# A change to a kernel

A Trainium2 kernel in raw Bass. Each change is traced through the code before it is run; then its result is given, and at the end why.

## The inputs

The reference program's inputs, by name, type and shape:

~~~text
x: float32 [3125, 64]
src: int32 [53125]
dst: int32 [53125]
edge_type_8: int32 [53125]
edge_weight: float32 [53125]
L0_gnn_weight_r: float32 [8, 64, 64]
L1_gnn_W_attn: float32 [64, 128]
L1_gnn_b_attn: float32 [64]
L1_gnn_w_out: float32 [64]
L2_gnn_Wxz: float32 [3, 64, 64]
L2_gnn_bxz: float32 [64]
L2_gnn_Whz: float32 [3, 64, 64]
L2_gnn_bhz: float32 [64]
L2_gnn_Wxr: float32 [3, 64, 64]
L2_gnn_bxr: float32 [64]
L2_gnn_Whr: float32 [3, 64, 64]
L2_gnn_bhr: float32 [64]
L2_gnn_Wxh: float32 [3, 64, 64]
L2_gnn_bxh: float32 [64]
L2_gnn_Whh: float32 [3, 64, 64]
L2_gnn_bhh: float32 [64]
L3_gnn_weight: float32 [64, 64]
L3_gnn_bias: float32 [64]
~~~

## The kernel

This version passes the check below. Parts that the changes do not touch are left out, as marked.

~~~python
from contextlib import ExitStack
import concourse.bass as bass
from concourse import mybir
from concourse.alu_op_type import AluOpType as ALU
F32, I32, BF16, I16 = mybir.dt.float32, mybir.dt.int32, mybir.dt.bfloat16, mybir.dt.int16
ACT = mybir.ActivationFunctionType
AX = mybir.AxisListType
PE_ENGINE = mybir.EngineType.PE
def gnn_kernel(nc, ins, out):
    P = 128
    N, D = ins["x"].shape
    E = ins["src"].shape[0]
    R = ins["L0_gnn_weight_r"].shape[0]
    NB = -(-N // P)
    NFULL = N // P
    NREST = N - NFULL * P
    T = -(-E // P)
    H = 8
    IT = T // (2 * H)
    assert IT * 2 * H == T and N < NB * P
    TC = -(-T // P)
    TL = T - (TC - 1) * P
    EFULL = E // P
    EREST = E - EFULL * P
    BANK = 512
    D1 = D + 1
    PER_BANK = BANK // D1
    EB = -(-(N + T - 1) // P)
    EXT = EB * P
    NODES = NB * P
    CELLS = NODES * EXT
    DUMP = CELLS + (1 << 14)
    PAIRS = DUMP + T * P
    ZERO_STEPS = NB
    VB = N // P
    SLOTS = 4
    SPAN = 8
    SLOT = SPAN * BANK
    VG = 5
    VSLOTS = NB // VG
    assert VSLOTS * VG == NB and VB == NB - 1 and EB - VB == BANK // P and PAIRS < 1 << 24 and VB * P % BANK == 0
    MAIN = VB * P // BANK
    EARLY = 48
    EPS = 1e-5
    KEEP = 0.2
    GT = 4
    NG = -(-NB // GT)
    PAIRED = -(-NB // 2)
    TURNS = 2
    QUADS = P // 32
    SPANS = -(-EB // SPAN)
    SPAN_CELLS = SPAN * P
    REST_CELLS = EXT - (SPANS - 1) * SPAN_CELLS
    assert REST_CELLS == BANK and VB % SPAN == 0 and SPAN % 2 == 0 and GT * P == BANK
    STEPS = NG * SPANS
    ctx = ExitStack()
    with ctx:
        def sb(name, shape, dt=F32):
            return ctx.enter_context(nc.sbuf_tensor(name, shape, dt))
        def ps(name, shape, dt=F32):
            return ctx.enter_context(nc.psum_tensor(name, shape, dt))
        def sem(name):
            return ctx.enter_context(nc.semaphore(name))
        relation_rows = nc.dram_tensor("relation_rows", [NB * P, R * D], F32).ap()
        attention_rows = nc.dram_tensor("attention_rows", [NB * P, 2 * D], F32).ap()
        support_rows = nc.dram_tensor("support_rows", [NB * P, D], F32).ap()
        pairs_by_src = nc.dram_tensor("pairs_by_src", [PAIRS, 1], F32).ap()
        key_rows = nc.dram_tensor("key_rows", [TC * P, P], F32).ap()
        local_rows = nc.dram_tensor("local_rows", [TC * P, P], BF16).ap()
        def carve(mem, at, shape, dt=F32):
            n = 1
            for x in shape:
                n *= x
            words = n // 2 if dt in (BF16, I16) else n
            view = mem[:, at:at + words]
            view = view if dt == F32 else view.bitcast(dt)
            if len(shape) == 2:
                view = view.rearrange("p (a b) -> p a b", a=shape[0])
            return view, at + words
        big = sb("big", [P, T * D1])
        edge_rows = big[:, :].rearrange("p (t c) -> p t c", t=T)
        relation_stage, at = carve(big, 0, [NB, R * D])
        hT_pair, at = carve(big, at, [PAIRED * P])
# ... lines 84 to 128 left out
        idx_src = sb("idx_src", [P, T], I32)
        col_local = sb("col_local", [P, T])
        col_weight = sb("col_weight", [P, T])
        score = sb("score", [P, T])
# ... lines 133 to 135 left out
        ext_node_f = sb("ext_node_f", [P, EB - VB])
        weight_e = score
        same_flags = sb("same_flags", [P, TC * P + 1])
        same = same_flags[:, 0:TC * P]
# ... lines 140 to 164 left out
        iota_row = sb("iota_row", [P, NB + 1])
        iota_bf = sb("iota_bf", [P, 2 * P], BF16)
        iota_part = sb("iota_part", [P, NB])
        zeros = sb("zeros", [P, BANK], BF16)
# ... lines 169 to 179 left out
        X = sb("X", [P, NB, D])
# ... lines 181 to 200 left out
        HOT, ROW = H * (2 * P + P // 2 + 2 * NB), H * 2 * D
        RINGS = 2 * (HOT + ROW + 2 * H * D)
# ... lines 203 to 205 left out
        rows2 = [carve(row_ring[h], 0, [H, 2 * D])[0] for h in range(2)]
        rows = [rows2[h][:, :, 0:D1] for h in range(2)]
        msg = [carve(rings, RINGS - (h + 1) * H * D, [H, D])[0] for h in range(2)]
        rest = [carve(rings, RINGS - (h + 3) * H * D, [H, D])[0] for h in range(2)]
        onehot, onehot_lo, onehot_hi, hi_parts = [], [], [], []
        onehot_t, local_ring = [], []
        for h in range(2):
            at = 0
            view, at = carve(hot_ring[h], at, [H, 2 * P])
            onehot.append(view)
            for kept, shape in ((onehot_lo, [H, P]), (onehot_hi, [H, NB]), (hi_parts, [H, 3 * NB])):
                view, at = carve(hot_ring[h], at, shape, BF16)
# ... lines 218 to 274 left out
        FREED = 2 * IT + 2
# ... lines 276 to 280 left out
        dups_read = sem("dups_read")
        rows_copied = sem("rows_copied")
        sums_by_act = sem("sums_by_act")
        sums_by_dve = sem("sums_by_dve")
# ... lines 285 to 328 left out
        expo_ready = sem("expo_ready")
        weight_ready = sem("weight_ready")
        gates_ready = sem("gates_ready")
        gates_done = sem("gates_done")
        vec = sem("vec")
        out_stored = sem("out_stored")
        RAW_LOADS = 4 * 3 + 5
        CONSTS = 13
        PASS_SLOTS = VSLOTS + NB
        EXT_LOADS = EB - VB + 1
        block = ctx.enter_context(nc.Block())
        def nodes_of(i):
            if i == MAIN:
                return sums_t[:, MAIN * BANK:NODES]
            span = sums_t[:, i // 2 * SPAN_CELLS:(i // 2 + 1) * SPAN_CELLS]
            return span.rearrange("p (b q c) -> p q b c", q=QUADS, c=32)[:, i % 2 * 2:i % 2 * 2 + 2]
        def bank_cells(i):
            if i == MAIN:
                return banks[MAIN][:, 0:NODES - MAIN * BANK]
            return banks[i].rearrange("p (q b c) -> p q b c", q=QUADS // 2, c=32)
        def span_run(i):
            return (SPAN_CELLS if i % SPANS < SPANS - 1 else REST_CELLS) // QUADS
        def turned_rows_of(i):
            return min(16, NODES // 32 - i // SPANS * 16)
        def turned_here(i):
            uses = [n for n in range(2 * PASS_SLOTS + i + 1) if n % SLOTS == (2 * PASS_SLOTS + i) % SLOTS]
            return sum(16 if n < 2 * PASS_SLOTS else 16 * QUADS for n in uses)
        def blocks_of(table):
            return table.rearrange("(b p) c -> p b c", p=P)
        @block.sync
        def _(sp):
            def broadcast_local(key, here):
                with sp.Fori(0, IT) as it:
                    for h in range(2):
                        sp.wait_ge(slot_free[key], it * 2 + h + 1)
                        sp.dma_start(local_ring[h][:, :],
                                     local_rows[bass.ds(it * (2 * H) + h * H, H), :].rearrange("(a t) p -> a (t p)", a=1)
                                     .to_broadcast([P, H * P])).then_inc(here[h], 16)
            def keys_step(it):
                for h in range(2):
                    sp.wait_ge(keys_read, it * 2 + h + 1)
                    sp.dma_start(key_ring[h][:, :],
                                 key_rows[bass.ds(it * (2 * H) + h * H, H), :].rearrange("(a t) p -> a (t p)", a=1)
                                 .to_broadcast([P, H * P])).then_inc(keys_here[h], 16)
            def zero_step(it):
                nothing = zeros[:, :].bitcast(F32).unsqueeze(1).to_broadcast([P, EXT * NB // NB // (BANK // 2), BANK // 2])
                sp.dma_start(pairs_by_src[bass.ds(it * (P * EXT), P * EXT), :]
                             .rearrange("(p k c) x -> p k (c x)", p=P, c=BANK // 2), nothing).then_inc(zeroed, 16)
            def slot_free_for(n):
                done = n - SLOTS + 1
                if 0 < done <= 2 * PASS_SLOTS:
                    sp.wait_ge(slot_done, done)
                elif done > 0:
                    sp.wait_ge(cells_turned, done - 2 * PASS_SLOTS)
# ... lines 383 to 395 left out
            def load_to_turn(steps):
                cells = pairs_by_src[0:CELLS, :].rearrange("(s p c) x -> p s (c x)", p=32, c=EXT)
                for i in steps:
                    n = 2 * PASS_SLOTS + i
                    slot_free_for(n)
                    s0, run, first = i // SPANS * 16, span_run(i), i % SPANS * SPAN_CELLS
                    rows_ = turned_rows_of(i)
                    for q in range(QUADS):
                        sp.dma_start(slot_mem[q * 32:(q + 1) * 32, n % SLOTS, 0:rows_ * run].rearrange("p (s c) -> p s c", s=rows_),
                                     cells[:, s0:s0 + rows_, first + q * run:first + (q + 1) * run]
                                     ).then_inc(slot_here[n % SLOTS], 16)
# ... lines 407 to 493 left out
            sp.dma_start(out[NFULL * P:N, :], X[0:NREST, NFULL, :]).then_inc(out_stored, 16)
            sp.wait_ge(out_stored, 16 * (-(-NFULL // GT) + 1))
        @block.gpsimd
        def _(pool):
            last = TC - 1
            pool.memset(raw_dst[:, last, :], 1 << 14).then_inc(raw_cleared, 1)
            pool.memset(raw_src[:, last, :], NODES - 1).then_inc(raw_cleared, 1)
            pool.memset(raw_type[:, last, :], 0).then_inc(raw_cleared, 1)
            pool.memset(raw_weight[:, last, :], 0.0).then_inc(raw_cleared, 1)
            pool.memset(prev_last[:, :, :], -1).then_inc(raw_cleared, 1)
            pool.memset(X[:, NFULL, :], 0.0).then_inc(x_cleared, 1)
            pool.iota(ext_node[:, :], [[0, EB - VB]], base=VB * P, channel_multiplier=1).then_inc(ext_cleared, 1)
            pool.memset(ident[:, :], 0.0).then_inc(consts_ready, 1)
            pool.iota(iota_wide, [[1, 2 * P]], base=0, channel_multiplier=0,
                      allow_small_or_imprecise_dtypes=True).then_inc(consts_ready, 1)
            pool.iota(iota_part[:, :], [[P, NB]], base=0, channel_multiplier=1,
                      allow_small_or_imprecise_dtypes=True).then_inc(consts_ready, 1)
            pool.memset(zeros[:, :], 0.0).then_inc(consts_ready, 1)
            pool.iota(ext_col[:, :, 0], [[P, TC]], base=N - 1, channel_multiplier=1,
                      allow_small_or_imprecise_dtypes=True).then_inc(consts_ready, 1)
            pool.iota(lane_i[:, :], [[0, 4]], base=0, channel_multiplier=1).then_inc(consts_ready, 1)
            pool.iota(group_at[:, :], [[1, 4]], base=0, channel_multiplier=0).then_inc(consts_ready, 1)
            pool.iota(dump_at, [[P, T]], base=DUMP, channel_multiplier=1,
                      allow_small_or_imprecise_dtypes=True).then_inc(consts_ready, 1)
            pool.wait_ge(consts_ready, 8)
            pool.affine_select(out=ident[:, :], in_=ident[:, :], compare_op=ALU.not_equal, fill=1.0,
                               base=0, pattern=[[-1, P]], channel_multiplier=1).then_inc(consts_ready, 1)
            pool.tensor_copy(iota_row[:, :], iota_wide[:, 0:NB + 1]).then_inc(consts_ready, 1)
            pool.tensor_copy(iota_bf[:, :], iota_wide).then_inc(consts_ready, 1)
            pool.memset(attend_dst[:, NB, :], 0.0).then_inc(consts_ready, 1)
            pool.memset(same_flags[:, TC * P:TC * P + 1], 0.0).then_inc(consts_ready, 1)
            def gather(key, table, ring, width, stores, shares):
                pool.wait_ge(table_stored[key], 16 * stores)
                with pool.Fori(0, IT) as it:
                    for h in range(2):
                        pool.wait_ge(idx_copied[key], it * 2 + h + 1)
                        for u in range(H):
                            if u % (H // shares) == 0:
                                pool.wait_ge(rows_free[key], it * (2 * shares) + (h * shares + u * shares // H + 1))
                                pool.nop(nofuse=True)
                            pool.indirect_dma_start(
                                ring[h][:, u, 0:width], None, table,
                                bass.IndirectOffsetOnAxis(ap=idx_ring[h][:, u:u + 1], axis=0),
                            ).then_inc(gathered[key][h], 16)
            def scatter(first, end):
                for t in range(first, end):
                    done = scattered[t // H % 2]
                    if t % H == 0 and t >= 2 * H:
                        pool.wait_ge(done, 16 * H * (t // (2 * H)))
                    pool.indirect_dma_start(pairs_by_src, bass.IndirectOffsetOnAxis(ap=idx_by_src[:, t:t + 1], axis=0),
                                            pair_val[:, t:t + 1], None).then_inc(done, 16)
            pair_val = dup_val[:, 2 * H:]
            pool.wait_ge(ones_ready, 2)
            gather("rel", relation_rows.rearrange("n (r f) -> (n r) f", r=R), rows, D, 5, 2)
            pool.wait_ge(zeroed, 16 * ZERO_STEPS)
            pool.wait_ge(idx_ready, 1)
            scatter(0, EARLY)
            gather("att", attention_rows, rows2, 2 * D, 1, 1)
            scatter(EARLY, T)
            pool.wait_ge(nodes_turned, 2)
            for k in range(SPANS - 1):
                pool.iota(node_at[:, k * SPAN_CELLS:(k + 1) * SPAN_CELLS], [[32, QUADS], [P, SPAN], [1, 32]],
                          base=k * SPAN_CELLS, channel_multiplier=0).then_inc(node_at_ready, 1)
            pool.iota(node_at[:, VB * P:NODES], [[1, NODES - VB * P]], base=VB * P, channel_multiplier=0
                      ).then_inc(node_at_ready, 1)
            pool.wait_ge(table_stored["gcn"], 16)
            for j in range(EB - VB):
                pool.indirect_dma_start(support[:, VB + j, :], None, support_rows,
                                        bass.IndirectOffsetOnAxis(ap=ext_node[:, j:j + 1], axis=0)
                                        ).then_inc(support_here, 16)
        @block.scalar
        def _(act):
            def std(k):
                act.wait_ge(var_ready, k + 1)
                act.activation(stat[3][:, :, :], stat[2][:, :, :], ACT.Sqrt).then_inc(std_ready, 1)
            def take_turned(s, to):
                for g in range(NG):
                    n = s * NG + g
                    w = min(GT, NB - g * GT) * P
                    act.wait_ge(turned, n + 1)
                    act.activation(to[:, g * GT * P:g * GT * P + w], work[n % 2][0:D, 0:w], ACT.Copy
                                   ).then_inc(turn_taken, 1)
            def copy_indices(index, it, h, sem):
                act.activation(idx_ring[h][:, :], index[:, bass.ds(it * (2 * H) + h * H, H)], ACT.Copy).then_inc(sem, 1)
            def feed_relations():
                for h in range(2):
                    copy_indices(idx_rel, 0, h, idx_copied["rel"])
                with act.Fori(0, IT - 1) as it:
                    for h in range(2):
                        act.wait_ge(gathered["rel"][h], (it + 1) * (16 * H))
                        copy_indices(idx_rel, it + 1, h, idx_copied["rel"])
            def copy_rows():
                with act.Fori(0, IT) as it:
                    for h in range(2):
                        act.wait_ge(slot_free["agg"], it * 2 + h + 1)
                        act.activation(rows[h][:, :, :], edge_rows[:, bass.ds(it * (2 * H) + h * H, H), :], ACT.Copy
                                       ).then_inc(rows_copied, 1)
            def take_sums(key):
                act.wait_ge(slot_free[key], FREED)
                for i in range(0, MAIN + 1, 2):
                    w = min(BANK, NODES - i * BANK)
                    act.activation(sums_t[0:D1, i * BANK:i * BANK + w], banks[i][0:D1, 0:w], ACT.Copy).then_inc(sums_by_act, 1)
            def take_ext(k):
                act.wait_ge(slot_done, k * PASS_SLOTS + VSLOTS)
                act.activation(ext_t.rearrange("p (b q c) -> p q b c", q=QUADS, c=32),
                               banks[MAIN].rearrange("p (q b c) -> p q b c", q=QUADS, c=32), ACT.Copy).then_inc(ext_t_ready, 1)
            def take_extra(n, half):
                for g in range(NG):
                    w = min(GT, NB - g * GT) * P
                    act.wait_ge(extra_done, n + g + 1)
                    act.activation(h_stack[half * D:(half + 1) * D, g * GT * P:g * GT * P + w],
                                   work[3][half * D:(half + 1) * D, 0:w], ACT.Copy).then_inc(extra_taken, 1)
            def take_banks(k):
                for i in range(0, MAIN + 1, 2):
                    act.wait_ge(sums_done, k * (MAIN - 1) + (i + 1 if i < MAIN else 1))
                    act.activation(nodes_of(i), bank_cells(i), ACT.Copy).then_inc(bank_by_act, 1)
            std(0)
            for g in range(-(-PAIRED // GT)):
                w = min(GT, PAIRED - g * GT) * P
                act.wait_ge(pair_turned, g + 1)
                act.activation(hT_pair[:, g * GT * P:g * GT * P + w], work[g % 2][:, 0:w], ACT.Copy).then_inc(pair_taken, 1)
            for b in range(NB):
                act.wait_ge(mm_done[0], b + 1)
                act.activation(relation_stage[:, b, :], table_banks[b % len(table_banks)], ACT.Copy).then_inc(mm_taken[0], 1)
            act.wait_ge(prep_taken, 1)
            feed_relations()
            take_sums("rel")
            act.wait_ge(var_ready, 2)
            act.activation(stat[3][:, :, :], stat[2][:, :, :], ACT.Sqrt).then_inc(std_ready, 1)
            std(2)
            take_turned(0, hT_att)
            act.wait_ge(mm_taken[1], NG)
            for h in range(2):
                copy_indices(idx_src, 0, h, idx_copied["att"])
            act.wait_ge(idx_ready, 1)
            def attention_step(it, last):
                for h in range(2):
                    act.wait_ge(gathered["att"][h], (it + 1) * (16 * H))
                    if not last:
                        copy_indices(idx_src, it + 1, h, idx_copied["att"])
                    act.activation(edge_rows[:, bass.ds(it * (2 * H) + h * H, H), 0:D], rows2[h][:, :, D:2 * D],
                                   ACT.Copy).then_inc(rows_kept, 1)
                    act.wait_ge(bank_read, it * 2 + h + 3)
                    act.activation(msg[h][:, :, :], msg[h][:, :, :], ACT.Tanh).then_inc(tanh_ready, 1)
            with act.Fori(0, IT - 1) as it:
                attention_step(it, False)
            attention_step(IT - 1, True)
            act.wait_ge(expo_ready, 1)
            act.activation(weight_e[:, :], expo[:, :], ACT.Exp).then_inc(weight_ready, 1)
            act.wait_ge(ones_ready, 3)
            copy_rows()
            take_sums("agg")
            std(3)
            take_ext(0)
            take_extra(1, 0)
            take_banks(0)
            take_ext(1)
            take_extra(1 + NG + 1, 1)
            take_banks(1)
            act.wait_ge(gates_ready, 1)
            act.activation(T_rows, stage[:, :, 0:D], ACT.Sigmoid, scale=-1.0).then_inc(gates_done, 1)
            act.activation(Tx1, stage[:, :, D:2 * D], ACT.Tanh).then_inc(gates_done, 1)
            std(4)
            take_turned(1, h_stack[0:D])
            for g in range(NG):
                w = min(GT, NB - g * GT) * P
                act.wait_ge(cells_used, (g + 1) * SPANS)
                act.activation(sums_t[:, g * BANK:g * BANK + w], work[g % 2][:, 0:w], ACT.Copy).then_inc(bank_by_act, 1)
        @block.tensor
        def _(pe):
            def turn(s, src, ready):
                pe.wait_ge(h_ready, ready)
                for g in range(NG):
                    n = s * NG + g
                    if n >= 2:
                        pe.wait_ge(turn_taken, n - 1)
                    for b in range(g * GT, min((g + 1) * GT, NB)):
                        c = (b - g * GT) * P
                        t = pe.transpose(work[n % 2][0:D, c:c + P], src[:, b, :], ident[:, :])
                    t.then_inc(turned, 1)
            def clear(bank):
                return pe.matmul(bank, zeros[:, 0:P], zeros[:, :], start=True, stop=False, skip_group_check=True)
            def clear_sums(key, wait=None):
                if wait is not None:
                    pe.wait_ge(wait, 2)
                for i in range(MAIN + 1):
                    m = clear(banks[i])
                    if i >= MAIN - 1:
                        m.then_inc(slot_free[key], 1)
            def add_up(key):
                with pe.Fori(0, IT) as it:
                    for h in range(2):
                        _, at = nc.values_load_multi_w_load_instructions(
                            block_at[0:1, bass.ds(it * (2 * H) + h * H, H)], engines=[PE_ENGINE], min_val=0, max_val=NB - 1,
                            skip_runtime_bounds_check_because="a node's block, below NB")
                        pe.wait_ge(onehot_ready[key], it * 2 + h + 1)
                        if key == "rel":
                            pe.wait_ge(gathered[key][h], (it + 1) * (16 * H))
                        else:
                            pe.wait_ge(rows_copied, it * 2 + h + 1)
                        for u in range(H):
                            for w in range(2):
                                m = pe.matmul(node_sums[:, bass.ds(at[u] * P + w * P, P)], rows[h][:, u, :],
                                              onehot[h][:, u, w * P:(w + 1) * P],
                                              start=False, stop=False, skip_group_check=True)
                            if key == "rel":
                                if u % (H // 2) == H // 2 - 1:
                                    m.then_inc(rows_free[key], 1)
                                m = pe.matmul(degree_bank[:, degree_at:degree_at + 3 * NB], onehot_lo[h][:, u, :],
                                              hi_parts[h][:, u, :], start=False, stop=False, skip_group_check=True)
                        if key == "rel":
                            pe.wait_ge(dups_read, it * 2 + h + 2)
                            for u in range(H):
                                m = pe.matmul(dup_bank[:, u * 7:(u + 1) * 7], eq[h][:, u, :],
                                              dup_right[:, bass.ds(it * (2 * H) + (h * H + u), 1), :]
                                              .rearrange("p a c -> p (a c)"), start=True, stop=True, skip_group_check=True)
                        m.then_inc(slot_free[key], 1)
            def turn_nodes(k):
                pe.wait_ge(sums_by_act, (k + 1) * (MAIN // 2 + 1))
                pe.wait_ge(sums_by_dve, (k + 1) * (MAIN // 2))
                for b in range(NB):
                    c = b // PER_BANK * BANK + b % PER_BANK * D1
                    t = pe.matmul(acc[:, c:c + D1], sums_t[0:D1, b * P:(b + 1) * P], ident[0:D1, 0:D1],
                                  start=True, stop=True, skip_group_check=True)
                t.then_inc(nodes_turned, 1)
            def look_up(key):
                for h in range(2):
                    pe.matmul(work[2 + h][:, :], zeros[:, 0:P], zeros[:, :], start=True, stop=True
                              ).then_inc(slot_free[key], 1)
                with pe.Fori(0, IT) as it:
                    for h in range(2):
                        _, at = nc.values_load_multi_w_load_instructions(
                            block_at[0:1, bass.ds(it * (2 * H) + h * H, H)], engines=[PE_ENGINE],
                            min_val=0, max_val=NB - 1,
                            skip_runtime_bounds_check_because="a node's block, below NB")
                        pe.wait_ge(onehot_ready[key], it * 2 + h + 1)
                        pe.wait_ge(bank_read, it * 2 + h + 1)
                        for u in range(H):
                            there = (attend_dst[:, :, :].rearrange("p b c -> p (b c)")[:, bass.ds(at[u] * D, 2 * D)])
                            for w in range(2):
                                m = pe.matmul(work[2 + h][:, u * D:(u + 1) * D], onehot_t[h][:, w, u * P:(u + 1) * P],
                                              there[:, w * D:(w + 1) * D], start=(w == 0), stop=False, skip_group_check=True)
                        m.then_inc(slot_free[key], 1)
            def rows_times(bank, half, rows_, cells):
                w = cells.shape[-1]
                return pe.matmul(bank[half * D:(half + 1) * D, 0:w], rows_, cells, start=False, stop=False,
                                 skip_group_check=True)
# ... lines 741 to 788 left out
            def turn_extra(first, src, half, n, b):
                g = b - first
                if 0 <= g < NG:
                    pe.wait_ge(extra_taken, n + g)
                    for x in range(g * GT, min((g + 1) * GT, NB)):
                        c = (x - g * GT) * P
                        t = pe.matmul(work[3][half * D:(half + 1) * D, c:c + P], src[:, x, :], ident[:, :],
                                      start=True, stop=True, skip_group_check=True)
                    t.then_inc(extra_done, 1)
            def bank_kept(k, i):
                if i % 2 == 0:
                    pe.wait_ge(bank_by_act, k * (MAIN // 2 + 1) + i // 2 + 1)
                else:
                    pe.wait_ge(bank_by_dve, k * (MAIN // 2) + i // 2 + 1)
            def turn_sums(k):
                for i in range(MAIN + 1):
                    bank_kept(k, i)
                for b in range(NB):
                    t = pe.matmul(acc[:, b * D:(b + 1) * D], sums_t[:, b * P:(b + 1) * P], fold_ident[:, :],
                                  start=True, stop=True, skip_group_check=True)
                t.then_inc(sums_turned, 1)
# ... lines 810 to 897 left out
            def second_extra(b):
                turn_extra(6, Tx1, 1, 1 + NG + 1, b)
                g = b - 6 - NG
                if 0 <= g < NG:
                    pe.wait_ge(extra_taken, 1 + NG + 1 + NG + g)
                    for x in range(g * GT, min((g + 1) * GT, NB)):
                        c = (x - g * GT) * P
                        m = pe.matmul(work[3][:, c:c + 2 * D], h_stack[:, x * P:(x + 1) * P],
                                      w_stack[:, :, :].rearrange("d g f -> d (g f)"), start=True, stop=True,
                                      skip_group_check=True)
                    m.then_inc(extra_done, 1)
# ... lines 909 to 930 left out
            def use_cells(i):
                g, k = divmod(i, SPANS)
                w = turned_rows_of(i) * 32
                if k == 0 and g >= 2:
                    pe.wait_ge(bank_by_act, 2 * (MAIN // 2 + 1) + g - 1)
                if i == SPANS - 1:
                    pe.wait_ge(support_here, 16 * (EB - VB))
                pe.wait_ge(cells_turned, i + 1)
                for b in range(span_run(i) // 32):
                    cb = k * SPAN + b
                    m = pe.matmul(work[g % 2][cb % 2 * D:(cb % 2 + 1) * D, 0:w], support[:, cb, :],
                                  turned_cells[:, i % TURNS, b * w:(b + 1) * w], start=(cb < 2), stop=(cb >= EB - 2),
                                  skip_group_check=True)
                m.then_inc(cells_used, 1)
            def turn_out(g):
                pe.wait_ge(bank_by_act, 2 * (MAIN // 2 + 1) + g + 1)
                if g >= 2:
                    pe.wait_ge(sums_added, g - 1)
                for b in range(g * GT, min((g + 1) * GT, NB)):
                    t = pe.matmul(work[2 + g % 2][:, (b - g * GT) * D:(b - g * GT + 1) * D], sums_t[:, b * P:(b + 1) * P],
                                  fold_ident[:, :], start=True, stop=True, skip_group_check=True)
                t.then_inc(sums_turned, 1)
            for i in range(STEPS):
                use_cells(i)
                if i > SPANS and i % SPANS == 1:
                    turn_out(i // SPANS - 1)
            turn_out(NG - 1)
        @block.vector
        def _(dve):
            steps = [0]
            def then(ins):
                steps[0] += 1
                ins.then_inc(vec, 1)
                dve.wait_ge(vec, steps[0])
            def per_node(a):
                return a[:, :, :].to_broadcast([P, NB, D])
            def layernorm(k, sqrt_no):
                then(dve.tensor_reduce(stat[0][:, :, :], X[:, :, :], AX.X, ALU.add))
                then(dve.tensor_single_scalar(stat[1][:, :, :], stat[0][:, :, :], 1.0 / D, ALU.mult))
                then(dve.tensor_tensor(xc[:, :, :], X[:, :, :], per_node(stat[1]), ALU.subtract))
                then(dve.tensor_tensor(sq[:, :, :], xc[:, :, :], xc[:, :, :], ALU.mult))
                then(dve.tensor_reduce(stat[0][:, :, :], sq[:, :, :], AX.X, ALU.add))
                dve.tensor_scalar(stat[2][:, :, :], stat[0][:, :, :], 1.0 / D, EPS, ALU.mult, ALU.add).then_inc(var_ready, 1)
                dve.wait_ge(std_ready, sqrt_no)
                then(dve.reciprocal(stat[4][:, :, :], stat[3][:, :, :]))
                then(dve.tensor_tensor(sq[:, :, :], xc[:, :, :], per_node(stat[4]), ALU.mult))
                dve.tensor_single_scalar(Hn[:, :, :], sq[:, :, :], 0.0, ALU.max).then_inc(h_ready, 1)
            def onehot_rows(key, here, it, h):
                dve.wait_ge(here[h], (it + 1) * 16)
                dve.wait_ge(slot_free[key], it * 2 + h + 1)
                for w in range(2):
                    o = dve.tensor_scalar(onehot_t[h][:, w, :], local_ring[h][:, :], iota_part[:, w:w + 1], None,
                                          ALU.is_equal)
                o.then_inc(onehot_ready[key], 1)
            def take_dups(it, h):
                got = dup_bank[:, 0:7 * H].rearrange("p (u k) -> p u k", k=7)
                cols = bass.ds(it * (2 * H) + h * H, H)
                dve.tensor_reduce(dup_val[:, cols], got[:, :, 0:3], AX.X, ALU.add)
                return dve.tensor_tensor(dup_seen[:, cols, :], got[:, :, 3:7],
                                         dup_mask[:, :].unsqueeze(1).to_broadcast([P, H, 4]), ALU.mult
                                         ).then_inc(dups_read, 1)
            def relation_hots():
                dve.sem_inc(rows_free["rel"], 4)
                dve.sem_inc(keys_read, 2)
                dve.wait_ge(table_stored["rel"], 16 * 5)
                with dve.Fori(0, IT) as it:
                    for h in range(2):
                        cols = bass.ds(it * (2 * H) + h * H, H)
                        dve.wait_ge(slot_free["rel"], it * 2 + h + 1)
                        take_dups(it, h)
                        dve.tensor_tensor(onehot_hi[h][:, :, :],
                                          iota_row[:, 0:NB].unsqueeze(1).to_broadcast([P, H, NB]),
                                          col_hi[:, cols].unsqueeze(2).to_broadcast([P, H, NB]),
                                          ALU.is_equal).then_inc(hi_ready, 1)
                        dve.wait_ge(keys_here[h], (it + 1) * 16)
                        for u in range(H):
                            col = bass.ds(it * (2 * H) + (h * H + u), 1)
                            o = dve.tensor_scalar(eq[h][:, u, :], key_ring[h][:, u * P:(u + 1) * P], col_key[:, col], None,
                                                  ALU.is_equal)
                        o.then_inc(keys_read, 1)
                        for u in range(H):
                            col = bass.ds(it * (2 * H) + (h * H + u), 1)
                            dve.tensor_scalar(onehot[h][:, u, :], iota_bf[:, :], col_local[:, col], None, ALU.is_equal)
                            dve.tensor_scalar(onehot_lo[h][:, u, :], iota_bf[:, 0:P], col_lo[:, col], None, ALU.is_equal)
                        dve.wait_ge(hi_ready, it * 2 + h + 1)
                        dve.tensor_tensor(hi_parts[h].rearrange("p t (k b) -> p t k b", k=3),
                                          onehot_hi[h].unsqueeze(2).to_broadcast([P, H, 3, NB]),
                                          degree_parts[:, cols, :].unsqueeze(3).to_broadcast([P, H, 3, NB]), ALU.mult
                                          ).then_inc(onehot_ready["rel"], 1)
            def weighted_hots():
                with dve.Fori(0, IT) as it:
                    for h in range(2):
                        dve.wait_ge(slot_free["agg"], it * 2 + h + 1)
                        for u in range(H):
                            col = bass.ds(it * (2 * H) + (h * H + u), 1)
                            o = dve.tensor_scalar(onehot[h][:, u, :], iota_bf[:, :], col_local[:, col], weight_e[:, col],
                                                  ALU.is_equal, ALU.mult)
                        o.then_inc(onehot_ready["agg"], 1)
            S = acc[:, 0:NB * D].rearrange("p (b d) -> p b d", b=NB)
            count = stat[5]
            whole_banks = NB // PER_BANK * PER_BANK
            def node_parts(to):
                n = whole_banks // PER_BANK
                got = acc[:, 0:n * BANK].rearrange("p (a x) -> p a x", a=n)[:, :, 0:PER_BANK * D1]
                left = acc[:, n * BANK:n * BANK + (NB - whole_banks) * D1]
                return ((to[:, 0:whole_banks, :].rearrange("p (a j) c -> p a j c", a=n),
                         got.rearrange("p a (j c) -> p a j c", c=D1)),
                        (to[:, whole_banks:NB, :], left.rearrange("p (j c) -> p j c", c=D1)))
            def take_sums(key):
                dve.wait_ge(slot_free[key], FREED)
                for i in range(1, MAIN + 1, 2):
                    dve.tensor_copy(sums_t[0:D1, i * BANK:(i + 1) * BANK], banks[i][0:D1, :]).then_inc(sums_by_dve, 1)
            def take_counts(k):
                dve.wait_ge(nodes_turned, k + 1)
                for to, got in node_parts(count):
                    o = dve.tensor_copy(to, got[..., D:D1])
                then(o)
            def divided_sums(key):
                then(dve.reciprocal(stat[4][:, :, :], stat[0 if key == "rel" else 1][:, :, :]))
                for (to, got), (by, _) in zip(node_parts(xc), node_parts(stat[4])):
                    dve.tensor_tensor(to, got[..., 0:D], by.to_broadcast([*to.shape]), ALU.mult
                                      ).then_inc(sums_taken[key], 1)
                dve.wait_ge(sums_taken[key], 2)
            def split_columns(values, three, rest):
                v = values[:, :].unsqueeze(2)
                then(dve.tensor_copy(three[:, :, 0:1], v))
                then(dve.tensor_tensor(rest, v, three[:, :, 0:1], ALU.subtract))
                then(dve.tensor_copy(three[:, :, 1:2], rest))
                then(dve.tensor_tensor(three[:, :, 2:3], rest, three[:, :, 1:2], ALU.subtract))
            def indices(key, out):
                then(dve.tensor_tensor(key_off, key, dump_at, ALU.subtract))
                then(dve.scalar_tensor_tensor(key_off, seen, 2.0, key_off, ALU.is_lt, ALU.mult))
                dve.tensor_tensor(out[:, :], key_off, dump_at, ALU.add).then_inc(idx_ready, 1)
            def propagate(k):
                if k == 0:
                    dve.wait_ge(node_at_ready, SPANS)
                    for j in range(EB - VB):
                        o = dve.tensor_scalar(carried[:, j, :], node_at, ext_node_f[:, j:j + 1], None, ALU.is_equal)
                    o.then_inc(carried_ready, 1)
                got = work[3][:, 0:(EB - VB) * D].rearrange("p (j d) -> p j d", d=D)
                part = [ext_parts[:, :, i * D:(i + 1) * D] for i in range(3)]
                dve.wait_ge(extra_done, k * (NG + 1) + 1)
                then(dve.tensor_copy(part[0], got))
                dve.tensor_tensor(ext_rest, got, part[0], ALU.subtract).then_inc(extra_taken, 1)
                dve.wait_ge(extra_taken, k * (NG + 1) + 1)
                then(dve.tensor_copy(part[1], ext_rest))
                dve.tensor_tensor(part[2], ext_rest, part[1], ALU.subtract).then_inc(ext_parts_ready, 1)
            def take_banks(k, last_slot):
                for i in range(1, MAIN, 2):
                    if i < MAIN - 1:
                        dve.wait_ge(sums_done, k * (MAIN - 1) + i + 1)
                    else:
                        dve.wait_ge(slot_done, last_slot)
                    dve.tensor_copy(nodes_of(i), bank_cells(i)).then_inc(bank_by_dve, 1)
            dve.wait_ge(consts_ready, CONSTS)
            dve.tensor_single_scalar(group_i[:, :], lane_i[:, :], 5, ALU.logical_shift_right)
            then(dve.tensor_single_scalar(lane_m[:, :], lane_i[:, :], 31, ALU.bitwise_and))
            dve.tensor_tensor(group_is[:, :], group_i[:, :], group_at[:, :], ALU.is_equal)
            dve.tensor_tensor(group_before[:, :], group_at[:, :], group_i[:, :], ALU.is_lt)
            dve.tensor_scalar(power_i[:, 0, :], lane_m[:, :], -2, 127, ALU.mult, ALU.add)
            then(dve.tensor_scalar(power_i[:, 1, :], lane_m[:, :], 2, 127, ALU.mult, ALU.add))
            then(dve.tensor_single_scalar(power_i[:, :, :], power_i[:, :, :], 23, ALU.logical_shift_left))
            dve.tensor_tensor(dup_power[:, :], group_is[:, :], power_i[:, 0, :].bitcast(F32), ALU.mult)
            then(dve.tensor_tensor(dup_scaled[:, :], group_is[:, :], power_i[:, 1, :].bitcast(F32), ALU.mult))
            dve.scalar_tensor_tensor(dup_mask[:, :], group_before[:, :], 2.0 ** 100, dup_scaled[:, :], ALU.mult, ALU.add)
            dve.tensor_copy(dup_right[:, :, 3:7], dup_power[:, :].unsqueeze(1).to_broadcast([P, T, 4]))
            dve.tensor_tensor(fold_ident[:, :], ident[:, 0:D], ident[:, D:2 * D], ALU.add)
            dve.wait_ge(x_loaded, 32)
            layernorm(0, 1)
            dve.wait_ge(raw_loaded, RAW_LOADS * 16)
            then(dve.tensor_single_scalar(block_i[:, :, :], raw_dst[:, :, 0:1], P.bit_length() - 1, ALU.logical_shift_right))
            then(dve.tensor_copy(block_f[:, :, :], block_i[:, :, :]))
            then(dve.tensor_single_scalar(block_first[:, :, :], block_f[:, :, :], float(P), ALU.mult))
            then(dve.tensor_tensor(row_local[:, :, :], raw_dst[:, :, :], block_first[:, :, :].to_broadcast([P, TC, P]),
                                   ALU.subtract))
            dve.tensor_copy(local_bf[:, :, :], row_local[:, :, :]).then_inc(rows_derived, 1)
            dve.tensor_single_scalar(src_hi_i[:, :, :], raw_src[:, :, :], P.bit_length() - 1, ALU.logical_shift_right)
            then(dve.tensor_single_scalar(src_lo_i[:, :, :], raw_src[:, :, :], P - 1, ALU.bitwise_and))
            dve.tensor_copy(row_hi[:, :, :], src_hi_i[:, :, :])
            dve.tensor_copy(row_lo[:, :, :], src_lo_i[:, :, :])
            dve.tensor_copy(row_src[:, :, :], raw_src[:, :, :])
            dve.tensor_copy(ends[:, :, 0:1], raw_dst[:, :, 0:1])
            dve.tensor_copy(ends[:, :, 1:2], raw_dst[:, :, P - 1:P])
            same3 = same.rearrange("p (c e) -> p c e", c=TC)
            dve.memset(same3[:, :, 0:1], 0.0)
            dve.tensor_tensor(same3[:, :, 1:P], raw_dst[:, :, 1:P], raw_dst[:, :, 0:P - 1], ALU.is_equal)
            dve.scalar_tensor_tensor(row_rel[:, :, :], raw_src[:, :, :], float(R), raw_type[:, :, :], ALU.mult, ALU.add)
            dve.tensor_copy(first_f[:, :, :], raw_dst[:, :, 0:1])
            then(dve.tensor_tensor(prev_f[:, :, :], prev_last[:, :, :], raw_dst[:, :, 0:1], ALU.is_equal))
            then(dve.tensor_tensor(ext_shift[:, :, :], ext_col[:, :, :], first_f[:, :, :], ALU.subtract))
            dve.tensor_tensor(row_key, raw_dst[:, :, :], raw_dst[:, :, 0:1].to_broadcast([P, TC, P]), ALU.is_equal)
            then(dve.tensor_tensor(ext_shift[:, :, :], ext_shift[:, :, :], prev_f[:, :, :], ALU.mult))
            then(dve.tensor_tensor(row_key, row_key, ext_shift[:, :, :].to_broadcast([P, TC, P]), ALU.mult))
# ... lines 1124 to 1132 left out
            dve.scalar_tensor_tensor(row_key, row_src, float(EXT), row_key, ALU.mult, ALU.add).then_inc(rows_derived, 1)
            for i, c in enumerate((idx_rel, idx_src, col_local, col_hi, col_lo, col_weight, col_key)):
                dve.wait_ge(prep_turned, i + 1)
                dve.tensor_copy(c[:, :], work[i % 2][:, 0:T]).then_inc(prep_taken, 1)
# ... lines 1137 to 1142 left out
            then(dve.tensor_copy(block_at[:, :], tile_block[0:1, :]))
            dve.tensor_tensor(whole[:, :], tile_ends[0:1, 0, :], tile_ends[0:1, 1, :], ALU.is_equal)
            dve.tensor_tensor(link[:, 1:T], tile_ends[0:1, 0, 1:T], tile_ends[0:1, 1, 0:T - 1], ALU.is_equal)
            dve.memset(link[:, 0:1], 0.0).then_inc(tile_info_ready, 1)
            dve.wait_ge(attn_w_turned, 1)
# ... lines 1148 to 1150 left out
            for h in range(2):
                dve.memset(rows[h][:, :, D:D1], 1.0).then_inc(ones_ready, 1)
            relation_hots()
            dve.wait_ge(slot_free["rel"], FREED - 1)
# ... lines 1155 to 1193 left out
            dve.wait_ge(mm_taken[1], NG)
            dve.memset(edge_rows[:, :, D:D1], 1.0).then_inc(ones_ready, 1)
            then(dve.scalar_tensor_tensor(rest[0][:, 0, :], w_out[:, :], -1.0, w_out[:, :], ALU.mult, ALU.max))
            then(dve.tensor_reduce(above[:, :], rest[0][:, 0, :], AX.X, ALU.add))
# ... lines 1198 to 1201 left out
            def score_step(it, last):
                for h in range(2):
# ... lines 1204 to 1218 left out
                    dve.wait_ge(prod_ready, it * 2 + h + 1)
                    dve.tensor_reduce(score[:, bass.ds(it * (2 * H) + h * H, H)], rest[h][:, :, :], AX.X, ALU.add
                                      ).then_inc(scores_ready, 1)
            with dve.Fori(0, IT - 1) as it:
# ... lines 1223 to 1225 left out
            dve.memset(V[:, TC - 1, :], 0.0)
            dve.tensor_scalar(shifted, score[:, :], above[:, 0:1], None, ALU.add).then_inc(shifted_ready, 1)
            dve.wait_ge(scores_turned, 1)
            dve.tensor_copy(V[:, 0:TC - 1, :], work[0][:, 0:(TC - 1) * P].rearrange("p (c e) -> p c e", c=TC - 1))
            then(dve.tensor_copy(V[0:TL, TC - 1, :], work[0][0:TL, (TC - 1) * P:TC * P]))
            def flat(a):
                return a.rearrange("p c e -> p (c e)")
            def scans():
                dve.tensor_tensor_scan(flat(prefix), same, flat(V), 0.0, ALU.mult, ALU.max)
                return dve.tensor_tensor_scan(flat(suffix)[:, ::-1], same_next[:, ::-1], flat(V)[:, ::-1], 0.0,
                                              ALU.mult, ALU.max)
# ... lines 1237 to 1256 left out
            dve.wait_ge(max_turned, 1)
            then(dve.tensor_scalar(shift, work[3][:, 0:T], above[:, 0:1], None, ALU.subtract))
            dve.tensor_tensor(expo, score[:, :], shift, ALU.subtract).then_inc(expo_ready, 1)
            dve.wait_ge(weight_ready, 1)
            weighted_hots()
            take_sums("agg")
            take_counts(1)
            then(dve.tensor_single_scalar(stat[0][:, :, :], count[:, :, :], 0.0, ALU.is_equal))
            then(dve.tensor_tensor(stat[1][:, :, :], stat[0][:, :, :], count[:, :, :], ALU.add))
            divided_sums("agg")
# ... lines 1267 to 1311 left out
            def turn_slot(i):
                n = 2 * PASS_SLOTS + i
                w, blocks = turned_rows_of(i) * 32, span_run(i) // 32
                dve.wait_ge(slot_here[n % SLOTS], turned_here(i))
                if i >= TURNS:
                    dve.wait_ge(cells_used, i - TURNS + 1)
                dve.transpose(turned_cells[:, i % TURNS, 0:blocks * w].rearrange("p (b s c) -> p s b c", b=blocks, c=32),
                              slot_mem[:, n % SLOTS, 0:blocks * w].rearrange("p (s b c) -> p s b c", b=blocks, c=32)
                              ).then_inc(cells_turned, 1)
            def add_out(g):
                bs = slice(g * GT, min((g + 1) * GT, NB))
                dve.wait_ge(sums_turned, g + 2)
                dve.tensor_tensor(X[:, bs, :], X[:, bs, :], work[2 + g % 2][:, 0:(bs.stop - bs.start) * D]
                                  .rearrange("p (b d) -> p b d", d=D), ALU.add).then_inc(sums_added, 1)
# ... lines 1326 to 1331 left out
_INS = ["x", "src", "dst", "edge_type_8", "edge_weight", "L0_gnn_weight_r", "L1_gnn_W_attn", "L1_gnn_b_attn",
        "L1_gnn_w_out", "L2_gnn_Wxz", "L2_gnn_bxz", "L2_gnn_bhz", "L2_gnn_Wxh", "L2_gnn_bxh", "L2_gnn_bhh",
        "L3_gnn_weight", "L3_gnn_bias"]
def kernel(**inputs):
# ... lines 1336 to 1340 left out
    aps = {n: nc.dram_tensor(f"in_{n}", arrays[f"in_{n}"].shape, mybir.dt.from_np(arrays[f"in_{n}"].dtype),
                             kind="ExternalInput").ap() for n in _INS}
    shape = inputs["x"].shape
    out = nc.dram_tensor("out_x", shape, F32, kind="ExternalOutput").ap()
# ... lines 1345 to 1348 left out
~~~

## The check

Each version is built for the chip and then run in the instruction-level simulator with its race detector on. The run must end, and the outputs must be finite and agree with the reference within bounds. A version can fail by a data race, a semaphore race, a deadlock, NaN or inf, wrong values, a read of memory that it has not written, or a refusal by the build. The simulator fills memory that was never written with NaN and refuses most reads of bytes that still belong to an earlier tile.

## Change 1, to the kernel above

~~~diff
--- before.py
+++ after.py
@@ -586,8 +586,11 @@
                 with act.Fori(0, IT) as it:
                     for h in range(2):
                         act.wait_ge(slot_free["agg"], it * 2 + h + 1)
-                        act.activation(rows[h][:, :, :], edge_rows[:, bass.ds(it * (2 * H) + h * H, H), :], ACT.Copy
-                                       ).then_inc(rows_copied, 1)
+                        for u in range(H):
+                            t = bass.ds(it * (2 * H) + (h * H + u), 1)
+                            o = act.activation(rows[h][:, u, :], edge_rows[:, t, :].rearrange("p a c -> p (a c)"), ACT.Copy,
+                                               scale=weight_e[:, t])
+                        o.then_inc(rows_copied, 1)
             def take_sums(key):
                 act.wait_ge(slot_free[key], FREED)
                 for i in range(0, MAIN + 1, 2):
@@ -641,6 +644,7 @@
             act.wait_ge(expo_ready, 1)
             act.activation(weight_e[:, :], expo[:, :], ACT.Exp).then_inc(weight_ready, 1)
             act.wait_ge(ones_ready, 3)
+            act.wait_ge(weight_ready, 1)
             copy_rows()
             take_sums("agg")
             std(3)
@@ -1023,8 +1027,7 @@
                         dve.wait_ge(slot_free["agg"], it * 2 + h + 1)
                         for u in range(H):
                             col = bass.ds(it * (2 * H) + (h * H + u), 1)
-                            o = dve.tensor_scalar(onehot[h][:, u, :], iota_bf[:, :], col_local[:, col], weight_e[:, col],
-                                                  ALU.is_equal, ALU.mult)
+                            o = dve.tensor_scalar(onehot[h][:, u, :], iota_bf[:, :], col_local[:, col], None, ALU.is_equal)
                         o.then_inc(onehot_ready["agg"], 1)
             S = acc[:, 0:NB * D].rearrange("p (b d) -> p b d", b=NB)
             count = stat[5]
~~~

### Trace

1. The hunks, in order.
 - `copy_rows` (ACT): one `[P, H, D1]` Copy per half becomes H Copies of `[P, D1]`, each with `scale=weight_e[:, t]`. It touches `rows[h]`, `edge_rows`, `weight_e` (the buffer `score`) and `rows_copied`.
 - ACT main line: `act.wait_ge(weight_ready, 1)` is added before `copy_rows()`.
 - `weighted_hots` (DVE): the multiply by `weight_e[:, col]` is dropped, so `onehot[h]` holds 0 or 1. `onehot_ready["agg"]` is untouched.

2. Indices. With H = 8, `t = it * 16 + h * 8 + u`. Trip it=0, h=0 gives 0..7 and h=1 gives 8..15. At it=1, h=0 it gives 16..23. At it=IT-1, h=1 it ends at 16*IT-1 = T-1, by `assert IT * 2 * H == T`. `edge_rows` has T rows and `score` is `[P, T]`, so both stay in bounds. The old slice covered the same eight rows per half, and row u still lands in `rows[h][:, u, :]`.

3. Shapes and legality. `edge_rows[:, t, :]` is `[P, 1, D1]`, and the rearrange makes it `[P, D1]`, equal to `rows[h][:, u, :]`. Both are F32 in SBUF. The scale is a `[P, 1]` F32 SBUF column. Does ACT accept that? The Trainium skill's ScalarE page gives `func(scale * in + bias)` with scale as an immediate or a per-partition pointer operand, so the operand form is provided for. The skill's separate page on ScalarE activation tables says that Copy gets its own operand handling in the compiler back end, without stating a ban on a pointer scale. That leaves a small residue of doubt, not a finding. A register-held column as a scalar is the form already used in `col_local[:, col]` on DVE.

4. Who writes `weight_e` before ACT reads it? `act.activation(weight_e[:, :], expo[:, :], ACT.Exp).then_inc(weight_ready, 1)` covers all T columns. Queue order on ACT alone would not prove that the bytes had landed; the new `act.wait_ge(weight_ready, 1)` does. One increment appears in the printed lines, and DVE also waits for 1; a second waiter consumes nothing. This read-after-write is closed by that wait.

5. Could `score` be overwritten under the new ACT reads? DVE's printed writes to it are the `score_step` reductions, earlier than `expo_ready`. Later DVE work passes `dve.wait_ge(slot_free[key], FREED)` in `take_sums("agg")`. FREED = 2*IT+2: two increments from the clears plus one per half. The final PE halves need `rows_copied` = 2*IT, hence completed ACT copies. Anything after that wait, left-out lines included, is ordered behind the scale reads.

6. The slot handoff. ACT waits `slot_free["agg"], it * 2 + h + 1`. For it=0 the values are 1 and 2, supplied by `clear_sums`. At it=1, h=0 the value is 3, after PE's last matmul of the first half 0. A middle trip it=k, h=1 needs 2k+2, met by half 1 of trip k-1. The last wait is 2*IT. PE waits `rows_copied, it * 2 + h + 1`, still one increment per half because `o.then_inc` sits outside the u loop.

7. Does the increment on u=7 cover u=0..6? ScalarE's queue is strict FIFO in the skill's description, and each Copy writes a separate row. The increment belongs to the eighth engine instruction itself, not to a trailing sequencer instruction. The eight Copies neither read one another's output nor overlap in writes. No gap is found here.

8. Is the arithmetic kept? Before, PE summed `(row, 1) * (w * hot)`; afterwards it sums `(w * row, w) * hot`. Column D of `edge_rows` is 1.0 from the memset counted by `ones_ready` 3, so scaled column D is w. `take_counts(1)` therefore still gets the weight sum, and `divided_sums("agg")` still divides by it. ACT computes in fp32 with fp32 storage, so only rounding moves.

9. Is any lane scaled wrongly? Edge lane p of tile t sits at partition p in `edge_rows`, `score` and `onehot`, so the per-partition scale matches its edge. A padding lane with a nonfinite weight would already have given 0 * w = NaN in the old one-hot; its weight was therefore finite. Its row is gathered data, and a zero hot removes the finite product.

10. DVE's new instruction has the form of `relation_hots`' `onehot` line: bf16 iota, F32 column, `None`, `is_equal`. It fills the same 2P columns. Removing its `weight_e` read leaves the `weight_ready` wait harmless. ACT needs nothing from DVE's hot loop except through PE, and PE needs both, so no cycle arises.

11. Weighing: no fault is found. The riskiest access is the read of `weight_e[:, t]` on ACT, closed by `act.wait_ge(weight_ready, 1)`. The remaining doubt is the builder's treatment of Copy with a pointer scale. The forecast is a pass.

Verdict before the run: it passes the check (chance of passing: 88 in 100).

### Result

The version passed the check. It also gave the right result on a Trainium2 chip.

## Why change 1 passed

A near version failed with a data race:

~~~text
RaceCondition: Single-core race (core 0)
READ(score) without proper synchronization with prior op WRITE(score) which is Activation instruction #252, but this READ is only synchronized with Activation instructions through #251.
Prior Instruction I-2139 : ACT Activation wait:S[expo_ready]>=1 out=[dt.float32@score_set:[[416, 128], [1, 416]]] in=[dt.float32@stage_mem_set+832:[[3200, 128], [1, 416]], 0, 1, 0] func=ActivationFunctionType.Exp  update:S[weight_ready]++1
[cut]
~~~

From that version to this one:

~~~diff
--- before.py
+++ after.py
@@ -645,4 +645,5 @@
             act.activation(weight_e[:, :], expo[:, :], ACT.Exp).then_inc(weight_ready, 1)
             act.wait_ge(ones_ready, 3)
+            act.wait_ge(weight_ready, 1)
             copy_rows()
             take_sums("agg")
~~~

The likeliest break is the new ACT read `scale=weight_e[:, t]`. `weight_e` is `score`, and the Exp that fills it is an earlier instruction on the same ACT queue. The added `act.wait_ge(weight_ready, 1)` makes ACT wait until Exp's own completion increment has arrived before `copy_rows()` begins.

The near version lacks only that line. Its message names the prior write as the Exp activation #252, with output `score_set` and update `S[weight_ready]++1`. It says a READ of `score` is synchronized with Activation instructions only through #251. The reader is cut off, but the scaled Copy in `copy_rows` is the only printed read of `weight_e` after the Exp, and the one differing line stands on ACT just before it.

The rule follows from the message and the one-line repair: queue position does not order a same-engine read after a write. The Trainium skill's VectorE page agrees: without a semaphore, a ScalarE accumulator output used as the next op's `scale` was read stale on trn2.

The values hold because the weight only moves from the one-hot to the rows. Column D, set to 1.0 under `ones_ready` 3, becomes w, so `take_counts(1)` still receives the weight sums. The full version also gave the right result on a chip; the near version's behaviour on a chip is not given.

The trace in hindsight. Step 4 decided it: it refused to rely on ACT queue order and closed the read of `weight_e` with `act.wait_ge(weight_ready, 1)`, the line whose absence fails the near version. Recounted: with T = 416 from the message, IT = 26, the last `slot_free["agg"]` wait is 52 and FREED is 54, matching steps 5 and 6. The result settles step 3's doubt: Copy with a pointer scale is accepted by the build, and the version ran correctly on the chip. Step 5 placed the `score_step` reductions before `expo_ready` although the calls of `score_step` are among the left-out lines.

To carry over. When an ACT instruction newly takes as its `scale` pointer a buffer that an earlier ACT instruction wrote, look for a wait that proves that writer complete, or an explicit drain, between the two; queue order alone is not enough.
